# A change to a kernel

A Trainium2 kernel in raw Bass. Each change is traced through the code before it is run; then its result is given, and at the end why.

## The inputs

From the reference program:

~~~python
kernel_name = 'mk_adj_preln_d2_adj_r2_c246d4'
~~~

The reference program's inputs, by name, type and shape:

~~~text
x: float32 [32, 256, 512]
adj: float32 [256, 256]
L0_gnn_W_lang: float32 [512, 512]
L0_gnn_W_grav: float32 [512, 512]
L0_gnn_W_V: float32 [512, 512]
L0_gnn_W_O: float32 [512, 512]
L0_gnn_gate_logit: float32 []
L0_gnn_log_sigma: float32 []
L1_gnn_bias: float32 [512]
~~~

## The kernel

This version passes the check below. Parts that the changes do not touch are left out, as marked.

~~~python
from contextlib import ExitStack
import concourse.bass as bass
from concourse import mybir
F32 = mybir.dt.float32
F32R = mybir.dt.float32r
ALU = mybir.AluOpType
ACT = mybir.ActivationFunctionType
P = 128
LN_EPS = 1e-5
EPS = 1e-8
def adjacency_block(nc, x, adj, w_lang_t, w_grav_t, w_v, w_o_t, gate_logit, log_sigma, bias, out):
    B, N, D = x.shape
    DC = D // P
    NC = N // P
    GP = 2
    C = GP * NC
    PAIRS = B // GP
    assert (D, N) == (512, 256) and PAIRS % 2 == 0 and PAIRS >= 4 and DC == C == 4
    x_pairs = x.rearrange("(p g) (k r) d -> p r (g k) d", g=GP, r=P)
    out_pairs = out.rearrange("(p g) (k r) d -> p r (g k) d", g=GP, r=P)
    with ExitStack() as ctx:
        def sb(name, shape, dt=F32):
            return ctx.enter_context(nc.sbuf_tensor(name, shape, dt))
        def hi_lo(name, shape):
            return [sb(name + "_hi", shape, F32R), sb(name + "_lo", shape, F32R)]
        def sem(name):
            return ctx.enter_context(nc.semaphore(name))
        ring = [ctx.enter_context(nc.psum_tensor(f"ring{j}", [P, 512], F32)) for j in range(3)]
        rows = ctx.enter_context(nc.psum_tensor("rows", [P, GP, N], F32))
        gram_l = [ctx.enter_context(nc.psum_tensor(f"gram_l{b}", [P, NC, N], F32)) for b in range(GP)]
        gram_g = [ctx.enter_context(nc.psum_tensor(f"gram_g{b}", [P, NC, N], F32)) for b in range(GP)]
        k_turned = gram_l
        PLACES = [(name, j) for name in ("zl_lo", "zg_lo", "x1_ready", "v_lo") for j in range(4)]
        TURNS_AND_OUTPUTS = [("hT_lo", 0), ("hT_lo", 1), ("out_ready", 0), ("hT_lo", 2), ("out_ready", 1), ("hT_lo", 3),
                             ("out_ready", 2), ("out_ready", 3)]
        H_TURNED = {0: gram_l[0], 1: gram_l[1], 3: gram_l[0]}
        PLACES += [place for place in TURNS_AND_OUTPUTS if place[0] != "hT_lo" or place[1] not in H_TURNED]
        assert len(PLACES) % 3 == 0
        def place_of(name, j):
            return PLACES.index((name, j))
        ident = sb("ident", [P, P])
# ... lines 42 to 50 left out
        w_lang = hi_lo("w_lang", [P, DC, D])
# ... lines 52 to 56 left out
        hT = hi_lo("hT", [P, DC, C * P])
# ... lines 58 to 74 left out
        def col(name, n=C, dt=F32):
            return sb("c_" + name, [P, n], dt)
# ... lines 77 to 90 left out
        names = """wait_carrier ld_x_0 ld_x_1 ld_x_2 ld_x_3 x_moved ld_adj ld_small ld_lang_0 ld_lang_1 ld_lang_2 ld_lang_3 ld_grav ld_wv ld_wo st_out_0 st_out_1 st_out_2 st_out_3
            c_inexact mm_inexact c_ident c_ones c_mask c_adj2 c_exp c_col c_lang_hi c_lang_lo c_grav_hi c_grav_lo
            c_wv_hi c_wv_lo c_wo_hi c_wo_lo mm_wvo c_vo_hi c_vo_lo
            stat0 var0 rstd0 norm0 h_ready mm_t hT_hi hT_lo
            mm_zl zl_hi zl_lo mm_zg zg_hi zg_lo mm_v v_hi v_lo
            mm_gl blocks_l_out mm_fix_l fixed_l dg_l nrm_c rn_ready rn_split diag_l mm_bcl kl_mask kl_sum
            mm_gg blocks_g_out mm_fix_g fixed_g dg_g sq_split diag_g mm_bcg sqb y_lin y_dist kg_exp kg_sum
            col_l col_g kg_scaled k_ready mm_kt kT_hi kT_lo
            mm_o x1_ready stat1 var1 rstd1 norm1 h1_f h1_hi h1_lo x1_bias mm_l out_ready""".split()
        S = {n: sem(n) for n in names}
        def after(eng, name, per, p, n):
            value = per * p + n
            if isinstance(value, int) and value <= 0:
                return
            eng.wait_ge(S[name], value)
        def standing_alone(eng):
            eng.sem_inc(S["wait_carrier"], 1)
        f = lambda t: t.bitcast(F32)
        def pairs(eng, one_pair, last_pair):
            one_pair(0, 0, first=True)
            later_pairs(eng, one_pair, last_pair)
        def later_pairs(eng, one_pair, last_pair):
            with eng.Fori(0, (PAIRS - 2) // 2) as turn:
                one_pair(2 * turn + 1, 1)
                one_pair(2 * turn + 2, 0)
            last_pair()
        def ring_bank(name, j):
            if name == "hT_lo" and j in H_TURNED:
                return H_TURNED[j][:].rearrange("p k n -> p (k n)")
            return ring[place_of(name, j) % 3][:]
        LAST = PAIRS - 1
        flat = lambda bank: bank[:].rearrange("p k n -> p (k n)")
        LAST_BANKS = {
            ("x1_ready", 0): (flat(gram_g[0]), ("y_lin", GP, LAST, 1)),
            ("x1_ready", 1): (flat(gram_g[1]), ("y_lin", GP, LAST, 2)),
            ("x1_ready", 2): (flat(gram_l[0]), ("kT_lo", GP, LAST, 1)),
            ("x1_ready", 3): (flat(gram_l[1]), ("kT_lo", GP, LAST, 2)),
            ("out_ready", 0): (flat(rows), ("sqb", 1, LAST, 1)),
            ("out_ready", 1): (ring_bank("out_ready", 1), ("out_ready", C, LAST, 2)),
            ("out_ready", 2): (flat(gram_g[0]), ("x1_ready", C, LAST, 1)),
            ("out_ready", 3): (flat(gram_g[1]), ("x1_ready", C, LAST, 2)),
        }
        def is_last(q):
            return isinstance(q, int) and q == LAST
        def result_bank(name, j, q):
            return LAST_BANKS[name, j][0] if is_last(q) else ring_bank(name, j)
        def x1_of(q):
            return x_in[LAST % 2] if is_last(q) else x1
        def affine_h1(eng, q, cs=range(C), half=0):
            after(eng, "norm1", 1, q, half + 1)
            for c in cs:
                eng.tensor_scalar(h[:, c, :], x1_of(q)[:, c, :], rs1[:, c:c + 1], nm1[:, c:c + 1],
                                  ALU.mult, ALU.add).then_inc(S["h1_f"], 1)
        block = ctx.enter_context(nc.Block())
        @block.sync
        def _(sp):
            def load(p, par, c):
                sp.dma_start(x_in[par][:, c, :], x_pairs[p][:, c, :]).then_inc(S[f"ld_x_{c}"], 16)
            for c in range(C):
                load(0, 0, c)
            by_rows = lambda w: w.rearrange("(c r) e -> r c e", r=P)
            for j in range(DC):
                e = slice(j * P, (j + 1) * P)
                sp.dma_start(raw_lang[:, :, e], by_rows(w_lang_t)[:, :, e]).then_inc(S[f"ld_lang_{j}"], 16)
            sp.dma_start(raw_grav[:], by_rows(w_grav_t)).then_inc(S["ld_grav"], 16)
            sp.dma_start(raw_v[:], by_rows(w_v)).then_inc(S["ld_wv"], 16)
            sp.dma_start(adj_raw[:], by_rows(adj)).then_inc(S["ld_adj"], 16)
            sp.wait_ge(S["c_grav_lo"], 1)
            sp.dma_start(raw_o[:], by_rows(w_o_t)).then_inc(S["ld_wo"], 16)
            sp.wait_ge(S["c_wv_lo"], 1)
            for c in range(C):
                load(1, 1, c)
            def store(q, c):
                after(sp, "out_ready", C, q + 1, c + 1)
                sp.dma_start(out_pairs[q][:, c, :], x1_of(q)[:, c, :]).then_inc(S[f"st_out_{c}"], 16)
            def one_pair(p, par, first=False):
                if not first:
                    for c in range(C):
                        after(sp, "x_moved", C, p - 1, c + 1)
                        load(p + 1, 1 - par, c)
                    for c in range(C):
                        store(p - 1, c)
            def last_pair():
                for q in (LAST - 1, LAST):
                    for c in range(C):
                        store(q, c)
            pairs(sp, one_pair, last_pair)
            for c in range(C):
                sp.wait_ge(S[f"st_out_{c}"], 16 + 16 * PAIRS)
        @block.tensor
        def _(pe):
            def product(dst, lhs, rhs, terms, then=None, passes=((0, 0), (0, 1), (1, 0))):
                todo = [(lhs(a, t), rhs(b, t)) for t in range(terms) for a, b in passes]
                for n, (l, r) in enumerate(todo):
                    mm = pe.matmul(dst, l, r, start=(n == 0), stop=(n == len(todo) - 1))
                if then is not None:
                    mm.then_inc(S[then], 1)
            def bank(reader, j, p, prior=None):
                place = place_of(reader, j)
                name, j = PLACES[(place - 3) % len(PLACES)]
                ahead = {"hT_lo": 1, "x1_ready": -1}.get(name, 0)
                if prior is not None:
                    after(pe, *prior)
                else:
                    after(pe, name, 4, p + ahead - (place < 3), j + 1)
                return ring[place % 3][:]
            def turn_h_chunk(p, j, prior=None):
                if j == 0:
                    after(pe, "h_ready", C, p + 1, C)
                if j in H_TURNED:
                    if j == 3:
                        after(pe, "hT_lo", DC, p + 1, 1)
                    dst = ring_bank("hT_lo", j)
                else:
                    dst = bank("hT_lo", j, p, prior)
                for c in range(C):
                    mm = pe.transpose(dst[:, c * P:(c + 1) * P], h[:, c, j * P:(j + 1) * P], ident[:])
                mm.then_inc(S["mm_t"], 1)
            def project_z(p, reader, w, done, split=None):
                for j in range(DC):
                    dst = bank(reader, j, p)
                    if split is not None:
                        pe.wait_ge(S[split], j + 1)
                    product(dst, lambda a, t: w[a][:, t, j * P:(j + 1) * P], lambda b, t: hT[b][:, t, :], DC, done)
            def project_v(p, js, first):
                for j in js:
                    dst = bank("v_lo", j, p, ("c_vo_lo", 0, 0, DC) if first and j < 3 else None)
                    product(dst, lambda a, t: hT[a][:, t, j * P:(j + 1) * P], lambda b, t: w_vo[b][:, t, :], DC, "mm_v")
            def gram(dst, z, parts, b, done):
                c = NC * b
                product(dst[b][:, 0, :], lambda a, t: z[a][:, t, c * P:(c + 1) * P],
                        lambda a, t: z[a][:, t, b * N:(b + 1) * N], DC)
                for t in range(DC):
                    mm = pe.matmul(dst[b][:, 1, :], z[0][:, t, (c + 1) * P:(c + 2) * P],
                                   parts[:, :, t, (c + 1) * P:(c + 2) * P], start=(t == 0), stop=(t == DC - 1))
                mm.then_inc(S[done], 1)
            def grams_l(p):
                after(pe, "zl_lo", DC, p, DC)
                for b in range(GP):
                    if is_last(p) and b == 1:
                        after(pe, "kT_lo", GP, p - 1, 2)
                    gram(gram_l, zl, zl_parts, b, "mm_gl")
            def grams_g(p, bs=range(GP)):
                after(pe, "zg_lo", DC, p, DC)
                for b in bs:
                    after(pe, "y_lin", GP, p - 1, b + 1)
                    gram(gram_g, zg, zg_parts, b, "mm_gg")
            def mirror(p, dst, blocks, copied, done):
                for b in range(GP):
                    after(pe, copied, GP, p, b + 1)
                    pe.matmul(dst[b][:, 1, P:2 * P], blocks[:, b, 1, :], ident[:], is_transpose=True,
                              start=False, stop=True, skip_group_check=True)
                    pe.transpose(dst[b][:, 1, 0:P], blocks[:, b, 0, :], ident[:]).then_inc(S[done], 1)
            def spread(done):
                for a in range(2):
                    mm = pe.matmul(rows[:].rearrange("p a n -> p (a n)"), ones_r[:], diag[a][:].rearrange("p c r -> p (c r)"),
                                   start=(a == 0), stop=(a == 1))
                mm.then_inc(S[done], 1)
            def turn_k(q, bs=range(GP)):
                for b in bs:
                    after(pe, "k_ready", GP, q, b + 1)
                    for m in range(NC):
                        for k in range(NC):
                            mm = pe.transpose(k_turned[b][:, m, k * P:(k + 1) * P], kl[b][:, k, m * P:(m + 1) * P], ident[:])
                    mm.then_inc(S["mm_kt"], 1)
            def free_bank(name, j, p):
                if is_last(p) and (name, j) == ("out_ready", 3):
                    return bank(name, j, p, ("v_lo", C, p, 3))
                if not is_last(p - 1):
                    return bank(name, j, p)
                dst, read = LAST_BANKS[name, j]
                after(pe, *read)
                return dst
            def attend(p, js=range(C)):
                for j in js:
                    b, k = divmod(j, NC)
                    dst = free_bank("x1_ready", j, p)
                    after(pe, "kT_lo", GP, p - 1, b + 1)
                    product(dst, lambda a, t: kT[b][a][:, t, k * P:(k + 1) * P], lambda a, t: v[a][:, NC * b + t, :], NC, "mm_o")
            def convolve(p, j, passes):
                b, m = divmod(j, NC)
                dst = free_bank("out_ready", j, p)
                after(pe, "h1_lo", C, p - 1, NC * (b + 1))
                product(dst, lambda a, t: adj2[a][:, t, m * P:(m + 1) * P], lambda a, t: h1s[a][:, NC * b + t, :], NC, "mm_l", passes)
            def one_pair(p, par, first=False, passes=None):
                after(pe, "hT_lo", DC, p, DC)
                if first:
                    project_z(p, "zl_lo", w_lang, "mm_zl", "c_lang_lo")
                    pe.wait_ge(S["c_inexact"], 1)
                    pe.matmul(rows[:].rearrange("p a n -> p (a n)"), ones_r[:], inexact, start=True, stop=True).then_inc(S["mm_inexact"], 1)
                    pe.wait_ge(S["c_grav_lo"], 1)
                    project_z(p, "zg_lo", w_grav, "mm_zg")
                    pe.wait_ge(S["c_wv_lo"], 1)
                    pe.wait_ge(S["c_wo_lo"], 1)
                    for j in range(DC):
                        dst = bank("x1_ready", j, p, ("c_vo_lo", 0, 0, 1) if j == 3 else None)
                        product(dst, lambda a, t: wv_s[a][:, t, j * P:(j + 1) * P], lambda b, t: wo_s[b][:, t, :], DC, "mm_wvo")
                else:
                    project_z(p, "zl_lo", w_lang, "mm_zl")
                    turn_k(p - 1)
                    project_z(p, "zg_lo", w_grav, "mm_zg")
                    attend(p)
                grams_l(p)
                grams_g(p)
                mirror(p, gram_l, blocks_l, "blocks_l_out", "mm_fix_l")
                project_v(p, (0,), first)
                mirror(p, gram_g, blocks_g, "blocks_g_out", "mm_fix_g")
                project_v(p, (1,), first)
                if first:
                    pe.wait_ge(S["c_inexact"], 2)
                after(pe, "diag_l", 2, p, 2)
                spread("mm_bcl")
                project_v(p, (2,), first)
                after(pe, "kl_sum", C, p, C)
                after(pe, "diag_g", 2, p, 2)
                spread("mm_bcg")
                project_v(p, (3,), first)
                for name, j in TURNS_AND_OUTPUTS:
                    if name == "hT_lo":
                        turn_h_chunk(p, j)
                    elif not first:
                        convolve(p, j, passes)
            def last_pair(passes):
                after(pe, "hT_lo", DC, LAST, DC)
                project_z(LAST, "zl_lo", w_lang, "mm_zl")
                turn_k(LAST - 1)
                project_z(LAST, "zg_lo", w_grav, "mm_zg")
                attend(LAST, (0,))
                grams_l(LAST)
                attend(LAST, (1,))
                mirror(LAST, gram_l, blocks_l, "blocks_l_out", "mm_fix_l")
                grams_g(LAST, (0,))
                attend(LAST, (2,))
                grams_g(LAST, (1,))
                after(pe, "diag_l", 2, LAST, 2)
                spread("mm_bcl")
                mirror(LAST, gram_g, blocks_g, "blocks_g_out", "mm_fix_g")
                attend(LAST, (3,))
                project_v(LAST, (0,), False)
                after(pe, "kl_sum", C, LAST, C)
                after(pe, "diag_g", 2, LAST, 2)
                spread("mm_bcg")
                project_v(LAST, (1, 2, 3), False)
                turn_k(LAST)
                convolve(LAST, 0, passes)
                attend(PAIRS, (0, 1))
                convolve(LAST, 1, passes)
                attend(PAIRS, (2, 3))
                convolve(LAST, 2, passes)
                convolve(LAST, 3, passes)
                for j in range(C):
                    convolve(PAIRS, j, passes)
            pe.wait_ge(S["c_ident"], 2)
            for j in range(C):
                turn_h_chunk(-1, j)
            pe.wait_ge(S["c_ones"], 3)
            one_pair(0, 0, first=True)
            def later(passes):
                later_pairs(pe, lambda p, par: one_pair(p, par, passes=passes), lambda: last_pair(passes))
            pe.wait_ge(S["c_inexact"], 3)
            flag = pe.value_load(is_inexact[0:1, 0:1])
            with pe.If(flag == 0):
                later(((0, 0), (0, 1)))
            with pe.Else():
                later(((0, 0), (0, 1), (1, 0)))
        @block.scalar
        def _(act):
            def round_hi(dst, src, done):
                act.activation(dst, src, ACT.Copy).then_inc(S[done], 1)
            def split_hi(p, made, place, dst, done, js=range(4)):
                for j in js:
                    after(act, made, 4, p, j + 1)
                    round_hi(dst[0][:, j, :], ring_bank(place, j), done)
            def normalise_h(p, par):
                after(act, "norm0", 1, p, 1)
                after(act, "mm_t", DC, p - 1, DC)
                if not (isinstance(p, int) and p < 2):
                    after(act, "h1_lo", C, p - 2, C)
                for c in range(C):
                    act.activation(h[:, c, :], x_in[par][:, c, :], ACT.Relu, bias=nm0[:, c:c + 1],
                                   scale=rs0[:, c:c + 1]).then_inc(S["h_ready"], 1)
            def normalise_h1(q, cs=range(C), half=0):
                after(act, "norm1", 1, q, half + 1)
                if is_last(q):
                    after(act, "mm_l", C, q - 1, cs[-1] + 1)
                for c in cs:
                    h1 = dict(bias=nm1[:, c:c + 1], scale=rs1[:, c:c + 1])
                    act.activation(h1s[0][:, c, :], x1_of(q)[:, c, :], ACT.Relu, **h1).then_inc(S["h1_hi"], 1)
                    if is_last(q):
                        act.activation(h[:, c, :], x1_of(q)[:, c, :], ACT.Relu, **h1).then_inc(S["h1_f"], 1)
            def copy_blocks(p, g, blocks, made, done):
                for b in range(GP):
                    after(act, made, GP, p, b + 1)
                    act.activation(blocks[:, b].rearrange("p a n -> p (a n)"),
                                   g[b][:].rearrange("p k n -> p (k n)")[:, P:3 * P], ACT.Copy).then_inc(S[done], 1)
            def copy_sq_rows(p):
                after(act, "mm_bcg", 1, p, 1)
                act.activation(sq_b[:], rows[:], ACT.Copy).then_inc(S["sqb"], 1)
            def clamp_distance(q, b):
                after(act, "y_lin", GP, q, b + 1)
                for k in range(NC):
                    c = NC * b + k
                    act.activation(kg[b][:, k, :], kg[b][:, k, :], ACT.Relu, bias=sq[:, c:c + 1]).then_inc(S["y_dist"], 1)
            def gauss(q, b):
                after(act, "y_dist", C, q, NC * (b + 1))
                act.activation(kg[b][:], kg[b][:], ACT.Exp, scale=scal[:, NEG_INV:NEG_INV + 1]).then_inc(S["kg_exp"], 1)
            def scale_g(q, b):
                after(act, "col_g", 3 * GP, q, 3 * (b + 1))
                for k in range(NC):
                    c = NC * b + k
                    act.activation(kg[b][:, k, :], kg[b][:, k, :], ACT.Copy, scale=fac_g[:, c:c + 1]).then_inc(S["kg_scaled"], 1)
            def kernel_hi(q, bs=range(GP)):
                for b in bs:
                    after(act, "mm_kt", GP, q, b + 1)
                    round_hi(kT[b][0][:], k_turned[b][:], "kT_hi")
            normalise_h(0, 0)
            split_hi(0, "mm_t", "hT_lo", hT, "hT_hi")
            act.wait_ge(S["ld_small"], 48)
            act.activation(scal[:, E_GATE:E_GATE + 1], scal[:, GATE:GATE + 1], ACT.Exp, scale=-1.0).then_inc(S["c_exp"], 1)
            act.activation(scal[:, SIGMA:SIGMA + 1], scal[:, LSIG:LSIG + 1], ACT.Exp).then_inc(S["c_exp"], 1)
            act.wait_ge(S["ld_grav"], 16)
            round_hi(w_grav[0][:], raw_grav[:], "c_grav_hi")
            def second_half_k(p):
                q = p - 1
                gauss(q, 0)
                gauss(q, 1)
                split_hi(p, "mm_zl", "zl_lo", zl, "zl_hi", (0,))
                scale_g(q, 0)
                split_hi(p, "mm_zl", "zl_lo", zl, "zl_hi", (1,))
                scale_g(q, 1)
                split_hi(p, "mm_zl", "zl_lo", zl, "zl_hi", (2, 3))
                kernel_hi(q)
                split_hi(p, "mm_zg", "zg_lo", zg, "zg_hi")
                copy_blocks(p, gram_l, blocks_l, "mm_gl", "blocks_l_out")
            def one_pair(p, par, first=False):
                if first:
                    split_hi(p, "mm_zl", "zl_lo", zl, "zl_hi", (0, 1))
                    act.wait_ge(S["ld_wv"], 16)
                    round_hi(wv_s[0][:], raw_v[:], "c_wv_hi")
                    split_hi(p, "mm_zl", "zl_lo", zl, "zl_hi", (2, 3))
                    act.wait_ge(S["ld_wo"], 16)
                    round_hi(wo_s[0][:], raw_o[:], "c_wo_hi")
                    split_hi(p, "mm_zg", "zg_lo", zg, "zg_hi")
                    split_hi(0, "mm_wvo", "x1_ready", w_vo, "c_vo_hi")
                    copy_blocks(p, gram_l, blocks_l, "mm_gl", "blocks_l_out")
                    copy_blocks(p, gram_g, blocks_g, "mm_gg", "blocks_g_out")
                else:
                    second_half_k(p)
                    normalise_h1(p - 1)
                    copy_blocks(p, gram_g, blocks_g, "mm_gg", "blocks_g_out")
                split_hi(p, "mm_v", "v_lo", v, "v_hi", (0, 1))
                normalise_h(p + 1, 1 - par)
                split_hi(p, "mm_v", "v_lo", v, "v_hi", (2,))
                copy_sq_rows(p)
                split_hi(p, "mm_v", "v_lo", v, "v_hi", (3,))
                split_hi(p + 1, "mm_t", "hT_lo", hT, "hT_hi")
            def last_pair():
                second_half_k(LAST)
                copy_blocks(LAST, gram_g, blocks_g, "mm_gg", "blocks_g_out")
                split_hi(LAST, "mm_v", "v_lo", v, "v_hi", (0,))
                copy_sq_rows(LAST)
                for b in range(GP):
                    clamp_distance(LAST, b)
                    gauss(LAST, b)
                split_hi(LAST, "mm_v", "v_lo", v, "v_hi", (1,))
                normalise_h1(LAST - 1, (0,))
                scale_g(LAST, 0)
                split_hi(LAST, "mm_v", "v_lo", v, "v_hi", (2,))
                scale_g(LAST, 1)
                normalise_h1(LAST - 1, (1,))
                split_hi(LAST, "mm_v", "v_lo", v, "v_hi", (3,))
                kernel_hi(LAST)
                normalise_h1(LAST - 1, (2, 3))
                for b in range(GP):
                    normalise_h1(LAST, (NC * b, NC * b + 1), half=b)
            pairs(act, one_pair, last_pair)
        @block.vector
        def _(dve):
            def rest_lo(dst, src, hi, done):
                dve.tensor_tensor(dst, src, f(hi), ALU.subtract).then_inc(S[done], 1)
            def split_lo(p, made, place, dst, done, js=range(4)):
                for j in js:
                    after(dve, made, 4, p, j + 1)
                    rest_lo(dst[1][:, j, :], ring_bank(place, j), dst[0][:, j, :], done)
            def statistics(src, st, made, cs):
                for c in cs:
                    dve.bn_stats(st[:, c, :], src[:, c, :]).then_inc(S[made], 1)
            def load_statistics(p, par, cs):
                for c in cs:
                    after(dve, f"ld_x_{c}", 16, p, 16)
                    statistics(x_in[par], st0, "stat0", (c,))
            def mean_variance(p, st, mv, made, var, cs=range(C)):
                after(dve, made, C, p, cs[-1] + 1)
                standing_alone(dve)
                for c in cs:
                    dve.bn_aggr(mv[:, c, :], st[:, c, :]).then_inc(S[var], 1)
            def shift(p, mv, rs, nm, rstd, norm, cs=range(C), half=0):
                after(dve, rstd, 2, p, 2 * half + 2)
                at = slice(cs[0], cs[-1] + 1)
                dve.scalar_tensor_tensor(out=nm[:, at], in0=mv[:, at, 0], scalar=-1.0, in1=rs[:, at],
                                         op0=ALU.mult, op1=ALU.mult).then_inc(S[norm], 1)
            def complete(p, g, blocks, made, done):
                for b in range(GP):
                    after(dve, made, GP, p, b + 1)
                    block_11 = g[b][:, 1, P:2 * P]
                    dve.tensor_tensor(block_11, block_11, blocks[:, b, 1, :], ALU.add).then_inc(S[done], 1)
            def diagonals(p, kind, g, dst, made, done):
                for b in range(GP):
                    after(dve, made, GP, p, b + 1)
                    for k in range(NC):
                        c = NC * b + k
                        dve.tensor_tensor_reduce(unused[:, kind, c, :], g[b][:, k, k * P:(k + 1) * P], ident[:], 1.0, 0.0,
                                                 ALU.mult, ALU.add, dst[:, c:c + 1]).then_inc(S[done], 1)
            def mask_cosine(p, b):
                dve.scalar_tensor_tensor(out=kl[b][:], in0=gram_l[b][:], scalar=0.0, in1=mask[:],
                                         op0=ALU.max, op1=ALU.mult).then_inc(S["kl_mask"], 1)
            def sum_cosine(p):
                after(dve, "mm_bcl", 1, p, 1)
                for c in range(C):
                    b, k = divmod(c, NC)
                    after(dve, "kl_mask", GP, p, b + 1)
                    dve.tensor_tensor_reduce(kl[b][:, k, :], kl[b][:, k, :], rows[:, b, :], 1.0, 0.0,
                                             ALU.mult, ALU.add, sum_l[:, c:c + 1]).then_inc(S["kl_sum"], 1)
            def factor_l(p):
                n = 4
                after(dve, "kl_sum", C, p, C)
                dve.tensor_tensor(deg_l[:], rn[:], sum_l[:], ALU.mult).then_inc(S["col_l"], 1)
                after(dve, "col_l", n, p, 1)
                dve.tensor_scalar(degc_l[:], deg_l[:], EPS, None, ALU.max).then_inc(S["col_l"], 1)
                after(dve, "col_l", n, p, 2)
                dve.reciprocal(inv_l[:], degc_l[:]).then_inc(S["col_l"], 1)
                after(dve, "col_l", n, p, 3)
                dve.scalar_tensor_tensor(out=fac_l[:], in0=inv_l[:], scalar=scal[:, W_L:W_L + 1], in1=rn[:],
                                         op0=ALU.mult, op1=ALU.mult).then_inc(S["col_l"], 1)
# ... lines 525 to 536 left out
            def sum_gauss(q, b):
# ... lines 538 to 544 left out
                after(dve, "kg_sum", C, q, NC * (b + 1))
                dve.tensor_scalar(degc_g[:, cs], sum_g[:, cs], EPS, None, ALU.max).then_inc(S["col_g"], 1)
                after(dve, "col_g", n, q, 3 * b + 1)
                dve.reciprocal(inv_g[:, cs], degc_g[:, cs]).then_inc(S["col_g"], 1)
                after(dve, "col_g", n, q, 3 * b + 2)
                dve.tensor_scalar(fac_g[:, cs], inv_g[:, cs], scal[:, W_G:W_G + 1], None, ALU.mult).then_inc(S["col_g"], 1)
            def mix(q, b):
                after(dve, "col_l", 4, q, 4)
                for k in range(NC):
                    c = NC * b + k
                    after(dve, "kg_scaled", C, q, c + 1)
                    ins = dve.scalar_tensor_tensor(out=kl[b][:, k, :], in0=kl[b][:, k, :], scalar=fac_l[:, c:c + 1],
                                                   in1=kg[b][:, k, :], op0=ALU.mult, op1=ALU.add)
                ins.then_inc(S["k_ready"], 1)
            def kernel_lo(q, bs=range(GP)):
                for b in bs:
                    after(dve, "kT_hi", GP, q, b + 1)
                    rest_lo(kT[b][1][:], k_turned[b][:], kT[b][0][:], "kT_lo")
            def residual(q, cs=range(C)):
                x1 = x1_of(q)
                for c in cs:
                    after(dve, "mm_o", C, q, c + 1)
                    if not is_last(q):
                        after(dve, "x_moved", C, q, c + 1)
                    dve.tensor_tensor(x1[:, c, :], x1[:, c, :], result_bank("x1_ready", c, q), ALU.add).then_inc(S["x1_ready"], 1)
                    after(dve, "x1_ready", C, q, c + 1)
                    statistics(x1, st1, "stat1", (c,))
            def split_h1(q, cs=range(C)):
                for c in cs:
                    after(dve, "h1_f", C, q, c + 1)
                    after(dve, "h1_hi", C, q, c + 1)
                    dve.scalar_tensor_tensor(out=h1s[1][:, c, :], in0=h[:, c, :], scalar=0.0, in1=f(h1s[0][:, c, :]),
                                             op0=ALU.max, op1=ALU.subtract).then_inc(S["h1_lo"], 1)
            def finish(q, cs=range(C)):
                x1 = x1_of(q)
                for c in cs:
                    after(dve, "x1_bias", C, q, c + 1)
                    after(dve, "mm_l", C, q, c + 1)
                    dve.tensor_tensor(x1[:, c, :], x1[:, c, :], result_bank("out_ready", c, q), ALU.add).then_inc(S["out_ready"], 1)
# ... lines 584 to 589 left out
            dve.tensor_copy(ones_r[:], ones[:]).then_inc(S["c_ones"], 1)
            for c in range(C):
                dve.wait_ge(S[f"ld_x_{c}"], 16)
                statistics(x_in[0], st0, "stat0", (c,))
            mean_variance(0, st0, mv0, "stat0", "var0")
            shift(0, mv0, rs0, nm0, "rstd0", "norm0")
            for j in range(DC):
                e = slice(j * P, (j + 1) * P)
                dve.wait_ge(S[f"ld_lang_{j}"], 16)
                dve.tensor_copy(w_lang[0][:, :, e], raw_lang[:, :, e]).then_inc(S["c_lang_hi"], 1)
                dve.wait_ge(S["c_lang_hi"], j + 1)
                rest_lo(w_lang[1][:, :, e], raw_lang[:, :, e], w_lang[0][:, :, e], "c_lang_lo")
            split_lo(0, "hT_hi", "hT_lo", hT, "hT_lo")
            dve.wait_ge(S["c_grav_hi"], 1)
            rest_lo(w_grav[1][:], raw_grav[:], w_grav[0][:], "c_grav_lo")
            dve.wait_ge(S["ld_adj"], 16)
            squares = blocks_g[:].rearrange("p b a n -> p b (a n)")
            dve.tensor_tensor(squares, adj_raw[:], adj_raw[:], ALU.mult).then_inc(S["c_adj2"], 1)
            dve.wait_ge(S["c_adj2"], 1)
            dve.tensor_copy(adj2[0][:], squares).then_inc(S["c_adj2"], 1)
            dve.wait_ge(S["c_adj2"], 2)
            rest_lo(adj2[1][:], squares, adj2[0][:], "c_adj2")
            dve.wait_ge(S["c_adj2"], 3)
            dve.tensor_scalar(inexact, f(adj2[1][:]).rearrange("p k n -> p (k n)"), 0.0, None, ALU.not_equal).then_inc(S["c_inexact"], 1)
            s = lambda i: scal[:, i:i + 1]
            dve.wait_ge(S["c_exp"], 2)
            steps = [
                lambda: dve.tensor_scalar(s(DEN), s(E_GATE), 1.0, None, ALU.add),
                lambda: dve.reciprocal(s(W_L), s(DEN)),
                lambda: dve.tensor_scalar(s(W_G), s(W_L), -1.0, 1.0, ALU.mult, ALU.add),
                lambda: dve.scalar_tensor_tensor(out=s(TWO_S2), in0=s(SIGMA), scalar=2.0, in1=s(SIGMA), op0=ALU.mult, op1=ALU.mult),
                lambda: dve.reciprocal(s(INV), s(TWO_S2)),
                lambda: dve.tensor_scalar(s(NEG_INV), s(INV), -1.0, None, ALU.mult),
            ]
            for n, step in enumerate(steps):
                step().then_inc(S["c_col"], 1)
                dve.wait_ge(S["c_col"], n + 1)
            def second_half_k(p):
                q = p - 1
                distance(q, 0)
                distance(q, 1)
                split_lo(p, "zl_hi", "zl_lo", zl, "zl_lo", (0,))
                sum_gauss(q, 0)
                sum_gauss(q, 1)
                split_lo(p, "zl_hi", "zl_lo", zl, "zl_lo", (1,))
                mix(q, 0)
                mix(q, 1)
                split_lo(p, "zl_hi", "zl_lo", zl, "zl_lo", (2, 3))
                kernel_lo(q)
            def one_pair(p, par, first=False):
                q = p - 1
                if first:
                    split_lo(p, "zl_hi", "zl_lo", zl, "zl_lo", (0, 1))
                    dve.wait_ge(S["c_wv_hi"], 1)
                    rest_lo(wv_s[1][:], raw_v[:], wv_s[0][:], "c_wv_lo")
                    split_lo(p, "zl_hi", "zl_lo", zl, "zl_lo", (2, 3))
                    dve.wait_ge(S["mm_inexact"], 1)
                    dve.tensor_reduce(most_inexact[:], rows[0:1].rearrange("p a n -> p (a n)"), mybir.AxisListType.X,
                                      ALU.max).then_inc(S["c_inexact"], 1)
                    dve.wait_ge(S["c_inexact"], 2)
                    dve.tensor_copy(is_inexact[:], most_inexact[:]).then_inc(S["c_inexact"], 1)
                    dve.wait_ge(S["c_wo_hi"], 1)
                    rest_lo(wo_s[1][:], raw_o[:], wo_s[0][:], "c_wo_lo")
                    split_lo(p, "zg_hi", "zg_lo", zg, "zg_lo")
                    split_lo(0, "c_vo_hi", "x1_ready", w_vo, "c_vo_lo")
                    load_statistics(1, 1, range(C))
                    mean_variance(1, st0, mv0, "stat0", "var0")
                    shift(1, mv0, rs0, nm0, "rstd0", "norm0")
                    dve.wait_ge(S["c_mask"], 2)
                else:
                    second_half_k(p)
                    split_lo(p, "zg_hi", "zg_lo", zg, "zg_lo", (0, 1))
                    load_statistics(p + 1, 1 - par, (0, 1))
                    split_lo(p, "zg_hi", "zg_lo", zg, "zg_lo", (2,))
                    load_statistics(p + 1, 1 - par, (2, 3))
                    mean_variance(p + 1, st0, mv0, "stat0", "var0")
                    split_lo(p, "zg_hi", "zg_lo", zg, "zg_lo", (3,))
                    shift(p + 1, mv0, rs0, nm0, "rstd0", "norm0")
                    residual(q)
                    mean_variance(q, st1, mv1, "stat1", "var1")
                    shift(q, mv1, rs1, nm1, "rstd1", "norm1")
                    affine_h1(dve, q)
                    split_h1(q, (0,))
                complete(p, gram_l, blocks_l, "mm_fix_l", "fixed_l")
                diagonals(p, 0, gram_l, nrm2, "fixed_l", "dg_l")
                if not first:
                    split_h1(q, (1,))
                for b in range(GP):
                    mask_cosine(p, b)
                complete(p, gram_g, blocks_g, "mm_fix_g", "fixed_g")
                diagonals(p, 1, gram_g, sq, "fixed_g", "dg_g")
                if not first:
                    split_h1(q, (2, 3))
                split_lo(p, "v_hi", "v_lo", v, "v_lo", (0,))
                sum_cosine(p)
                split_lo(p, "v_hi", "v_lo", v, "v_lo", (1,))
                factor_l(p)
                split_lo(p, "v_hi", "v_lo", v, "v_lo", (2,))
                split_lo(p, "v_hi", "v_lo", v, "v_lo", (3,))
                for name, j in TURNS_AND_OUTPUTS:
                    if name == "hT_lo":
                        split_lo(p + 1, "hT_hi", "hT_lo", hT, "hT_lo", (j,))
                    elif not first:
                        finish(q, (j,))
            def last_pair():
                before = LAST - 1
                v_lo = lambda j: split_lo(LAST, "v_hi", "v_lo", v, "v_lo", (j,))
                second_half_k(LAST)
                split_lo(LAST, "zg_hi", "zg_lo", zg, "zg_lo")
                residual(before, (0,))
                complete(LAST, gram_l, blocks_l, "mm_fix_l", "fixed_l")
                diagonals(LAST, 0, gram_l, nrm2, "fixed_l", "dg_l")
                residual(before, (1,))
                mask_cosine(LAST, 0)
                residual(before, (2,))
                complete(LAST, gram_g, blocks_g, "mm_fix_g", "fixed_g")
                diagonals(LAST, 1, gram_g, sq, "fixed_g", "dg_g")
                mask_cosine(LAST, 1)
                sum_cosine(LAST)
                residual(before, (3,))
                distance(LAST, 0)
                distance(LAST, 1)
                mean_variance(before, st1, mv1, "stat1", "var1")
                factor_l(LAST)
                v_lo(0)
                shift(before, mv1, rs1, nm1, "rstd1", "norm1")
                sum_gauss(LAST, 0)
                v_lo(1)
                sum_gauss(LAST, 1)
                mix(LAST, 0)
                mix(LAST, 1)
                split_h1(before, (0, 1))
                kernel_lo(LAST)
                v_lo(2)
                v_lo(3)
                split_h1(before, (2, 3))
                residual(LAST, (0, 1))
                mean_variance(LAST, st1, mv1, "stat1", "var1", (0, 1))
                finish(before, (0,))
                residual(LAST, (2,))
                shift(LAST, mv1, rs1, nm1, "rstd1", "norm1", (0, 1), 0)
                residual(LAST, (3,))
                mean_variance(LAST, st1, mv1, "stat1", "var1", (2, 3))
                split_h1(LAST, (0,))
                finish(before, (1,))
                split_h1(LAST, (1,))
                shift(LAST, mv1, rs1, nm1, "rstd1", "norm1", (2, 3), 1)
                finish(before, (2, 3))
                split_h1(LAST, (2, 3))
                finish(LAST)
            pairs(dve, one_pair, last_pair)
        @block.gpsimd
        def _(pool):
            def rstd(p, mv, ve, rs, var, done, cs=range(C), half=0):
                at = slice(cs[0], cs[-1] + 1)
                after(pool, var, C, p, cs[-1] + 1)
                standing_alone(pool)
                pool.tensor_scalar(ve[:, at], mv[:, at, 1], LN_EPS, None, ALU.add).then_inc(S[done], 1)
                after(pool, done, 2, p, 2 * half + 1)
                pool.tensor_tensor(rs[:, at], ve[:, at], neg_half[:, at], ALU.pow).then_inc(S[done], 1)
            def diagonal_tiles(p, src, parts, split, done, tiles_used, pair):
                standing_alone(pool)
                pool.tensor_copy(parts[0][:], src[:]).then_inc(S[split], 1)
                after(pool, split, 2, p, 1)
                pool.tensor_tensor(parts[1][:], src[:], f(parts[0][:]), ALU.subtract).then_inc(S[split], 1)
                after(pool, tiles_used, 1, pair, 1)
                for a in range(2):
                    after(pool, split, 2, p, a + 1)
                    pool.tensor_tensor(diag[a][:], ident[:].unsqueeze(1).broadcast_to([P, C, P]),
                                       f(parts[a][:]).unsqueeze(2).broadcast_to([P, C, P]), ALU.mult).then_inc(S[done], 1)
            def add_bias(q, cs=range(C)):
                x1 = x1_of(q)
                for c in cs:
                    after(pool, "h1_lo", C, q, c + 1)
                    pool.tensor_tensor(x1[:, c, :], x1[:, c, :], bias_b[:], ALU.add).then_inc(S["x1_bias"], 1)
            def inverse_norms(p):
                after(pool, "dg_l", C, p, C)
                standing_alone(pool)
                pool.tensor_scalar(nrm2c[:], nrm2[:], EPS * EPS, None, ALU.max).then_inc(S["nrm_c"], 1)
                after(pool, "nrm_c", 1, p, 1)
                after(pool, "col_l", 4, p - 1, 4)
                pool.tensor_tensor(rn[:], nrm2c[:], neg_half[:], ALU.pow).then_inc(S["rn_ready"], 1)
                after(pool, "rn_ready", 1, p, 1)
                diagonal_tiles(p, rn, rn_s, "rn_split", "diag_l", "mm_bcg", p - 1)
            def square_norms(p):
                after(pool, "dg_g", C, p, C)
                diagonal_tiles(p, sq, sq_s, "sq_split", "diag_g", "mm_bcl", p)
            def move_x(q, par):
                for c in range(C):
                    after(pool, f"st_out_{c}", 16, q, 16)
                    if c == 0:
                        after(pool, "h_ready", C, q, C)
                    standing_alone(pool)
                    pool.tensor_copy(x1[:, c, :], x_in[par][:, c, :]).then_inc(S["x_moved"], 1)
            pool.dma_start(scal[:, GATE:GATE + 1], gate_logit.to_broadcast([P, 1])).then_inc(S["ld_small"], 16)
            pool.dma_start(scal[:, LSIG:LSIG + 1], log_sigma.to_broadcast([P, 1])).then_inc(S["ld_small"], 16)
            pool.dma_start(bias_b[:], bias.unsqueeze(0).broadcast_to([P, D])).then_inc(S["ld_small"], 16)
            pool.memset(ident[:], 0.0).then_inc(S["c_ident"], 1)
            pool.wait_ge(S["c_ident"], 1)
            pool.affine_select(out=ident[:], in_=ident[:], compare_op=ALU.not_equal, fill=1.0, base=0,
# ... lines 790 to 793 left out
            for k in range(NC):
                pool.affine_select(out=mask[:, k, :], in_=adj_raw[:, k, :], compare_op=ALU.not_equal, fill=0.0,
                                   base=k * P, pattern=[[-1, N]], channel_multiplier=1).then_inc(S["c_mask"], 1)
            def one_pair(p, par, first=False):
                q = p - 1
                if not first:
                    move_x(q, 1 - par)
                rstd(p + 1, mv0, ve0, rs0, "var0", "rstd0")
                if not first:
                    rstd(q, mv1, ve1, rs1, "var1", "rstd1")
                inverse_norms(p)
                square_norms(p)
                if not first:
                    add_bias(q)
            def last_pair():
                before = LAST - 1
                move_x(before, 0)
                inverse_norms(LAST)
                square_norms(LAST)
                rstd(before, mv1, ve1, rs1, "var1", "rstd1")
                affine_h1(pool, before)
                add_bias(before)
                for b in range(GP):
                    rstd(LAST, mv1, ve1, rs1, "var1", "rstd1", (NC * b, NC * b + 1), half=b)
                add_bias(LAST)
            pairs(pool, one_pair, last_pair)
def kernel(**inputs):
# ... lines 821 to 836 left out
    args = [nc.dram_tensor("in_" + name, a.shape, F32, kind="ExternalInput").ap() for name, a in arrays.items()]
    out = nc.dram_tensor("out", arrays["x"].shape, F32, kind="ExternalOutput").ap()
# ... lines 839 to 842 left out
~~~

## The check

Each version is built for the chip and then run in the instruction-level simulator with its race detector on. The run must end, and the outputs must be finite and agree with the reference within bounds. A version can fail by a data race, a semaphore race, a deadlock, NaN or inf, wrong values, a read of memory that it has not written, or a refusal by the build. The simulator fills memory that was never written with NaN and refuses most reads of bytes that still belong to an earlier tile.

## Change 1, to the kernel above

~~~diff
--- before.py
+++ after.py
@@ -118,6 +118,8 @@
             if name == "hT_lo" and j in H_TURNED:
                 return H_TURNED[j][:].rearrange("p k n -> p (k n)")
             return ring[place_of(name, j) % 3][:]
+        def first_bank(name, j):
+            return ring_bank("v_lo", 1) if (name, j) == ("hT_lo", 3) else ring_bank(name, j)
         LAST = PAIRS - 1
         flat = lambda bank: bank[:].rearrange("p k n -> p (k n)")
         LAST_BANKS = {
@@ -179,10 +181,13 @@
                 sp.wait_ge(S[f"st_out_{c}"], 16 + 16 * PAIRS)
         @block.tensor
         def _(pe):
-            def product(dst, lhs, rhs, terms, then=None, passes=((0, 0), (0, 1), (1, 0))):
-                todo = [(lhs(a, t), rhs(b, t)) for t in range(terms) for a, b in passes]
-                for n, (l, r) in enumerate(todo):
-                    mm = pe.matmul(dst, l, r, start=(n == 0), stop=(n == len(todo) - 1))
+            def product(dst, lhs, rhs, terms, then=None, passes=((0, 0), (0, 1), (1, 0)), term_ready=None):
+                for t in range(terms):
+                    if term_ready is not None:
+                        term_ready(t)
+                    for a, b in passes:
+                        mm = pe.matmul(dst, lhs(a, t), rhs(b, t), start=(t == 0 and (a, b) == passes[0]),
+                                       stop=(t == terms - 1 and (a, b) == passes[-1]))
                 if then is not None:
                     mm.then_inc(S[then], 1)
             def bank(reader, j, p, prior=None):
@@ -194,7 +199,7 @@
                 else:
                     after(pe, name, 4, p + ahead - (place < 3), j + 1)
                 return ring[place % 3][:]
-            def turn_h_chunk(p, j, prior=None):
+            def turn_h_chunk(p, j):
                 if j == 0:
                     after(pe, "h_ready", C, p + 1, C)
                 if j in H_TURNED:
@@ -202,16 +207,24 @@
                         after(pe, "hT_lo", DC, p + 1, 1)
                     dst = ring_bank("hT_lo", j)
                 else:
-                    dst = bank("hT_lo", j, p, prior)
+                    dst = bank("hT_lo", j, p)
                 for c in range(C):
                     mm = pe.transpose(dst[:, c * P:(c + 1) * P], h[:, c, j * P:(j + 1) * P], ident[:])
                 mm.then_inc(S["mm_t"], 1)
-            def project_z(p, reader, w, done, split=None):
+            def turn_h_by_rows(p):
+                for c in range(C):
+                    pe.wait_ge(S["h_ready"], C * p + c + 1)
+                    for j in range(DC):
+                        mm = pe.transpose(first_bank("hT_lo", j)[:, c * P:(c + 1) * P], h[:, c, j * P:(j + 1) * P], ident[:])
+                        if c == C - 1:
+                            mm.then_inc(S["mm_t"], 1)
+            def project_z(p, reader, w, done, split=None, h_parts=False):
                 for j in range(DC):
                     dst = bank(reader, j, p)
                     if split is not None:
                         pe.wait_ge(S[split], j + 1)
-                    product(dst, lambda a, t: w[a][:, t, j * P:(j + 1) * P], lambda b, t: hT[b][:, t, :], DC, done)
+                    product(dst, lambda a, t: w[a][:, t, j * P:(j + 1) * P], lambda b, t: hT[b][:, t, :], DC, done,
+                            term_ready=(lambda t: after(pe, "hT_lo", DC, p, t + 1)) if h_parts and j == 0 else None)
             def project_v(p, js, first):
                 for j in js:
                     dst = bank("v_lo", j, p, ("c_vo_lo", 0, 0, DC) if first and j < 3 else None)
@@ -273,9 +286,8 @@
                 after(pe, "h1_lo", C, p - 1, NC * (b + 1))
                 product(dst, lambda a, t: adj2[a][:, t, m * P:(m + 1) * P], lambda a, t: h1s[a][:, NC * b + t, :], NC, "mm_l", passes)
             def one_pair(p, par, first=False, passes=None):
-                after(pe, "hT_lo", DC, p, DC)
                 if first:
-                    project_z(p, "zl_lo", w_lang, "mm_zl", "c_lang_lo")
+                    project_z(p, "zl_lo", w_lang, "mm_zl", "c_lang_lo", h_parts=True)
                     pe.wait_ge(S["c_inexact"], 1)
                     pe.matmul(rows[:].rearrange("p a n -> p (a n)"), ones_r[:], inexact, start=True, stop=True).then_inc(S["mm_inexact"], 1)
                     pe.wait_ge(S["c_grav_lo"], 1)
@@ -286,7 +298,7 @@
                         dst = bank("x1_ready", j, p, ("c_vo_lo", 0, 0, 1) if j == 3 else None)
                         product(dst, lambda a, t: wv_s[a][:, t, j * P:(j + 1) * P], lambda b, t: wo_s[b][:, t, :], DC, "mm_wvo")
                 else:
-                    project_z(p, "zl_lo", w_lang, "mm_zl")
+                    project_z(p, "zl_lo", w_lang, "mm_zl", h_parts=True)
                     turn_k(p - 1)
                     project_z(p, "zg_lo", w_grav, "mm_zg")
                     attend(p)
@@ -304,15 +316,19 @@
                 after(pe, "kl_sum", C, p, C)
                 after(pe, "diag_g", 2, p, 2)
                 spread("mm_bcg")
+                if first:
+                    after(pe, "v_lo", C, p, 3)
+                    turn_h_by_rows(p + 1)
+                    project_v(p, (3,), first)
+                    return
                 project_v(p, (3,), first)
                 for name, j in TURNS_AND_OUTPUTS:
                     if name == "hT_lo":
                         turn_h_chunk(p, j)
-                    elif not first:
+                    else:
                         convolve(p, j, passes)
             def last_pair(passes):
-                after(pe, "hT_lo", DC, LAST, DC)
-                project_z(LAST, "zl_lo", w_lang, "mm_zl")
+                project_z(LAST, "zl_lo", w_lang, "mm_zl", h_parts=True)
                 turn_k(LAST - 1)
                 project_z(LAST, "zg_lo", w_grav, "mm_zg")
                 attend(LAST, (0,))
@@ -341,8 +357,7 @@
                 for j in range(C):
                     convolve(PAIRS, j, passes)
             pe.wait_ge(S["c_ident"], 2)
-            for j in range(C):
-                turn_h_chunk(-1, j)
+            turn_h_by_rows(0)
             pe.wait_ge(S["c_ones"], 3)
             one_pair(0, 0, first=True)
             def later(passes):
@@ -357,10 +372,10 @@
         def _(act):
             def round_hi(dst, src, done):
                 act.activation(dst, src, ACT.Copy).then_inc(S[done], 1)
-            def split_hi(p, made, place, dst, done, js=range(4)):
+            def split_hi(p, made, place, dst, done, js=range(4), bank=ring_bank):
                 for j in js:
                     after(act, made, 4, p, j + 1)
-                    round_hi(dst[0][:, j, :], ring_bank(place, j), done)
+                    round_hi(dst[0][:, j, :], bank(place, j), done)
             def normalise_h(p, par):
                 after(act, "norm0", 1, p, 1)
                 after(act, "mm_t", DC, p - 1, DC)
@@ -404,7 +419,7 @@
                     after(act, "mm_kt", GP, q, b + 1)
                     round_hi(kT[b][0][:], k_turned[b][:], "kT_hi")
             normalise_h(0, 0)
-            split_hi(0, "mm_t", "hT_lo", hT, "hT_hi")
+            split_hi(0, "mm_t", "hT_lo", hT, "hT_hi", bank=first_bank)
             act.wait_ge(S["ld_small"], 48)
             act.activation(scal[:, E_GATE:E_GATE + 1], scal[:, GATE:GATE + 1], ACT.Exp, scale=-1.0).then_inc(S["c_exp"], 1)
             act.activation(scal[:, SIGMA:SIGMA + 1], scal[:, LSIG:LSIG + 1], ACT.Exp).then_inc(S["c_exp"], 1)
@@ -443,7 +458,7 @@
                 split_hi(p, "mm_v", "v_lo", v, "v_hi", (2,))
                 copy_sq_rows(p)
                 split_hi(p, "mm_v", "v_lo", v, "v_hi", (3,))
-                split_hi(p + 1, "mm_t", "hT_lo", hT, "hT_hi")
+                split_hi(p + 1, "mm_t", "hT_lo", hT, "hT_hi", bank=first_bank if first else ring_bank)
             def last_pair():
                 second_half_k(LAST)
                 copy_blocks(LAST, gram_g, blocks_g, "mm_gg", "blocks_g_out")
@@ -468,10 +483,10 @@
         def _(dve):
             def rest_lo(dst, src, hi, done):
                 dve.tensor_tensor(dst, src, f(hi), ALU.subtract).then_inc(S[done], 1)
-            def split_lo(p, made, place, dst, done, js=range(4)):
+            def split_lo(p, made, place, dst, done, js=range(4), bank=ring_bank):
                 for j in js:
                     after(dve, made, 4, p, j + 1)
-                    rest_lo(dst[1][:, j, :], ring_bank(place, j), dst[0][:, j, :], done)
+                    rest_lo(dst[1][:, j, :], bank(place, j), dst[0][:, j, :], done)
             def statistics(src, st, made, cs):
                 for c in cs:
                     dve.bn_stats(st[:, c, :], src[:, c, :]).then_inc(S[made], 1)
@@ -599,7 +614,7 @@
                 dve.tensor_copy(w_lang[0][:, :, e], raw_lang[:, :, e]).then_inc(S["c_lang_hi"], 1)
                 dve.wait_ge(S["c_lang_hi"], j + 1)
                 rest_lo(w_lang[1][:, :, e], raw_lang[:, :, e], w_lang[0][:, :, e], "c_lang_lo")
-            split_lo(0, "hT_hi", "hT_lo", hT, "hT_lo")
+            split_lo(0, "hT_hi", "hT_lo", hT, "hT_lo", bank=first_bank)
             dve.wait_ge(S["c_grav_hi"], 1)
             rest_lo(w_grav[1][:], raw_grav[:], w_grav[0][:], "c_grav_lo")
             dve.wait_ge(S["ld_adj"], 16)
@@ -686,10 +701,13 @@
                 factor_l(p)
                 split_lo(p, "v_hi", "v_lo", v, "v_lo", (2,))
                 split_lo(p, "v_hi", "v_lo", v, "v_lo", (3,))
+                if first:
+                    split_lo(p + 1, "hT_hi", "hT_lo", hT, "hT_lo", bank=first_bank)
+                    return
                 for name, j in TURNS_AND_OUTPUTS:
                     if name == "hT_lo":
                         split_lo(p + 1, "hT_hi", "hT_lo", hT, "hT_lo", (j,))
-                    elif not first:
+                    else:
                         finish(q, (j,))
             def last_pair():
                 before = LAST - 1
~~~

### Trace

1. The hunks, in order.
- `first_bank` is new: `("hT_lo", 3)` goes to `ring_bank("v_lo", 1)`, everything else to `ring_bank`.
- `product` is rewritten as nested loops over `t` and `passes`, with an optional `term_ready(t)`.
- `turn_h_chunk` loses `prior`. `turn_h_by_rows` is new: it waits on `h_ready` per row chunk, writes four banks, and increments `mm_t` at the last chunk.
- `project_z` gains `h_parts`: waits on `hT_lo` per term for `j == 0`.
- PE `one_pair` and `last_pair` lose `after(pe, "hT_lo", DC, p, DC)` at the top.
- In the first pair, PE waits `v_lo` for 3, turns h of pair 1 by rows, then runs `project_v(3)` and returns.
- The prologue uses `turn_h_by_rows(0)`.
- ACT `split_hi` and DVE `split_lo` gain `bank`; pairs 0 and 1 of hT use `first_bank`. DVE's first pair returns after hT.

2. Bank numbers. `PLACES` has zl at 0-3, zg at 4-7, x1_ready at 8-11, v_lo at 12-15, then out 0 at 16, hT 2 at 17, out 1 at 18, out 2 at 19, out 3 at 20. The total is 21. Modulo 3: zl is rings 0,1,2,0; v is 0,1,2,0; hT 2 is ring 2; out 0..3 are 1,0,1,2. So `first_bank` gives gram_l[0], gram_l[1], ring 2, ring 1: four distinct banks, none of them ring 0.

3. Is `product` the same sequence? The old list ran t outermost and passes inside; the new loops do too. `start` holds only at t = 0 with `passes[0]`, `stop` only at the last t with `passes[-1]`. The pairs inside each tuple are distinct, including the two-pass convolve form, so exactly one start and one stop appear. The lambdas run at once, so their `j` is current. Same matmuls, same flags.

4. Prologue, pair 0. `turn_h_by_rows(0)` waits `h_ready` 1,2,3,4; `normalise_h(0, 0)` increments once per chunk. Row c reads `h[:, c, ...]`, while ACT may be writing chunk c+1: disjoint bytes. At c = 3 the increments come after j = 0,1,2,3, so `mm_t` = j+1 means bank j has all four column blocks, since the Trainium skill states in its tensor engine page that matmuls start and complete in program order. ACT may read gram_l[0] while PE still writes gram_l[1], ring 2 and ring 1; these are different banks, so no collision. ACT, via `bank=first_bank`, and DVE, likewise, read the banks written. The old chunk-3 wait for `hT_lo` 1 existed because chunk 3 shared gram_l[0] with chunk 0; it no longer does.

5. Pair 0, zl. `bank("zl_lo", 0, 0)` computes out_ready with 4·(-1)+2 = -2, so no wait; ring 0 is untouched by the prologue. Then `c_lang_lo` ≥ 1, then `hT_lo` ≥ 1,2,3,4 before terms 0..3. Term t reads `hT[b][:, t, :]`, and DVE increment t+1 follows its write of `dst[1][:, t, :]` and its wait on `hT_hi` t+1, so both halves are covered. Could zl 1 (ring 1) overwrite hT 3 or zl 2 (ring 2) overwrite hT 2 before they are read? Their own bank waits are negative here. The matmuls of j = 0, earlier on the same queue, already stood behind `hT_lo` ≥ 4, which implies all DVE reads and, through `hT_hi`, all ACT reads. No deadlock arises: DVE makes `c_lang_lo` and then hT, neither waiting on zl.

6. Pair 0, end. After `spread("mm_bcg")` PE waits `v_lo` ≥ 3, then turns pair 1.
- Ring 2 last held v 2, ring 1 last held v 1; `v_lo` 3 covers DVE's reads and, through `v_hi`, ACT's.
- gram_l was read by `diagonals`, `mask_cosine` and `copy_blocks`. PE has waited `kl_sum` 4, and `sum_cosine` waits `kl_mask` for both b; diagonals led to `diag_l`; the block copies precede `complete`. Free.
- `h_ready` is awaited at 5..8. `normalise_h(1)` increments to 8 after `mm_t` ≥ 4, that is after every pair 0 transpose.

7. Does the new order hang? PE now holds `project_v(3)` behind `h_ready` 8 and `v_lo` 3. ACT order is v 0, v 1, `normalise_h(1)`, v 2, sq rows, v 3, hT. h needs `norm0` of pair 1, made by DVE's `shift(1, ...)` in its first-pair preamble with Pool's `rstd(1)`; neither needs v 3. v 2 needs `mm_v` 3, already issued; sq rows need `mm_bcg`, already issued. DVE reaches v 2 after `factor_l`, which needs only `kl_sum` and constants. Every wait is met by work ahead of it.

8. The riskiest point: `mm_t` 5 now comes before `project_v(3)`, which still reads hT of pair 0. Formerly that product preceded the transposes, so `mm_t` ordered the overwrite of hT. Can ACT overwrite `hT[0]` too soon? ACT's program has `split_hi(p, "mm_v", ..., (3,))` before the hT split, and it waits `mm_v` ≥ 4, incremented by the last matmul of that product. DVE writes `hT[1]` only after `hT_hi` ≥ 5, issued later by ACT, and after its own v 3 split that waits `v_hi` 4. That overwrite is ordered.

9. `project_v(3)` writes ring 0 (place 15); `bank` waits `v_lo` ≥ 1, the reader of v 0. ACT and DVE meanwhile read hT banks, none of them ring 0.

10. Pair 1 start without the top wait. zl 0 writes ring 0, last read by v 3. `bank` asks out_ready ≥ 4·0+2. The stores' `q + 1` suggests the counter starts offset by 4 (left-out lines, not guessed at), so this may protect nothing. Before the first matmul, though, `term_ready(0)` waits `hT_lo` ≥ 5. DVE's v 3 read is its instruction just before hT 0; VectorE is strict FIFO, and hT 0 waits `hT_hi` 5, which ACT posts after `mm_v` 4. ACT's ring 0 read preceded `v_hi` 4. Is FIFO completion enough? The removed wait for `hT_lo` 8 drew on that DVE order too; the new one is merely nearer, and both are in-order PSUM-to-SBUF subtracts of equal size. zl 1 and zl 2 in rings 1 and 2 come after terms that waited `hT_lo` 8, clearing `first_bank`'s hT 3 and hT 2.

11. A middle pair, p = 2. Ring 0 was out 1: out_ready ≥ 4·1+2 = 6. DVE `finish` counts consistently with the store's `q + 1`. Ring 1 waits out 2, ring 2 out 3. hT 2 sits in ring 2 and is read before `hT_lo` 11, while zl 2 comes after term 3's `hT_lo` 12. DVE's order hT 0, hT 1, out 0, hT 2, out 1, hT 3, out 2, out 3 meets PE's zl waits in any order, as all transposes and convolutions are already issued. `turn_k` writes gram_l only after zl, behind `hT_lo` 12. `last_pair` runs the same with p = LAST.

12. h overwritten in pair 1: `affine_h1` on DVE follows its wait on `hT_hi` 8, hence `mm_t` 8. `normalise_h(2)` waits `mm_t` 8. Counts remain four per pair.

13. Forecast. No fault was found. The riskiest new access is hT of pair 1 written after early transposes, closed by ACT's wait on `mm_v` 4; next is zl 0 on ring 0, closed by `hT_lo` 5. A pass is expected.

Verdict before the run: it passes the check (chance of passing: 88 in 100).

### Result

The version passed the check.

## Why change 1 passed

A near version failed with a data race:

~~~text
RaceCondition: Single-core race (core 0)
READ(hT_hi) without proper synchronization with prior op WRITE(hT_hi) which is Activation instruction #39, but this READ is only synchronized with Activation instructions through #38.
Prior Instruction I-2900 : ACT Activation wait:S[mm_t]>=6 out=[dt.float32r@hT_hi_set+512:[[2048, 128], [1, 512]]] in=[dt.float32@gram_l1_set:[[512, 128], [1, 512]], 0, 1, 0] func=ActivationFunctionType.Copy  update:S[hT_hi]++1
[cut]
~~~

From that version to this one (the hunks that bear on the fault; 6 others are left out):

~~~diff
--- before.py
+++ after.py
@@ -212,17 +212,21 @@
                     mm = pe.transpose(dst[:, c * P:(c + 1) * P], h[:, c, j * P:(j + 1) * P], ident[:])
                 mm.then_inc(S["mm_t"], 1)
-            def project_z(p, reader, w, done, split=None):
+            def turn_h_by_rows(p):
+                for c in range(C):
+                    pe.wait_ge(S["h_ready"], C * p + c + 1)
+                    for j in range(DC):
+                        mm = pe.transpose(first_bank("hT_lo", j)[:, c * P:(c + 1) * P], h[:, c, j * P:(j + 1) * P], ident[:])
+                        if c == C - 1:
+                            mm.then_inc(S["mm_t"], 1)
+            def project_z(p, reader, w, done, split=None, h_parts=False):
                 for j in range(DC):
                     dst = bank(reader, j, p)
                     if split is not None:
                         pe.wait_ge(S[split], j + 1)
-                    product(dst, lambda a, t: w[a][:, t, j * P:(j + 1) * P], lambda b, t: hT[b][:, t, :], DC, done)
+                    product(dst, lambda a, t: w[a][:, t, j * P:(j + 1) * P], lambda b, t: hT[b][:, t, :], DC, done,
+                            term_ready=(lambda t: after(pe, "hT_lo", DC, p, t + 1)) if h_parts and j == 0 else None)
             def project_v(p, js, first):
                 for j in js:
-                    if first and j == 3:
-                        after(pe, "hT_lo", DC, p + 1, 1)
-                        dst = first_bank("v_lo", j)
-                    else:
-                        dst = bank("v_lo", j, p, ("c_vo_lo", 0, 0, DC) if first else None)
+                    dst = bank("v_lo", j, p, ("c_vo_lo", 0, 0, DC) if first and j < 3 else None)
                     product(dst, lambda a, t: hT[a][:, t, j * P:(j + 1) * P], lambda b, t: w_vo[b][:, t, :], DC, "mm_v")
             def gram(dst, z, parts, b, done):
@@ -314,18 +317,17 @@
                 after(pe, "diag_g", 2, p, 2)
                 spread("mm_bcg")
-                if not first:
+                if first:
+                    after(pe, "v_lo", C, p, 3)
+                    turn_h_by_rows(p + 1)
                     project_v(p, (3,), first)
+                    return
+                project_v(p, (3,), first)
                 for name, j in TURNS_AND_OUTPUTS:
                     if name == "hT_lo":
-                        if first and j == 2:
-                            after(pe, "v_lo", C, p, 3)
-                        turn_h_chunk(p, j, first)
-                    elif not first:
+                        turn_h_chunk(p, j)
+                    else:
                         convolve(p, j, passes)
-                if first:
-                    project_v(p, (3,), first)
             def last_pair(passes):
-                after(pe, "hT_lo", DC, LAST, DC)
-                project_z(LAST, "zl_lo", w_lang, "mm_zl")
+                project_z(LAST, "zl_lo", w_lang, "mm_zl", h_parts=True)
                 turn_k(LAST - 1)
                 project_z(LAST, "zg_lo", w_grav, "mm_zg")
@@ -461,10 +458,6 @@
                 split_hi(p, "mm_v", "v_lo", v, "v_hi", (2,))
                 copy_sq_rows(p)
-                if first:
-                    split_hi(p + 1, "mm_t", "hT_lo", hT, "hT_hi", bank=first_bank)
-                    split_hi(p, "mm_v", "v_lo", v, "v_hi", (3,), bank=first_bank)
-                else:
-                    split_hi(p, "mm_v", "v_lo", v, "v_hi", (3,))
-                    split_hi(p + 1, "mm_t", "hT_lo", hT, "hT_hi")
+                split_hi(p, "mm_v", "v_lo", v, "v_hi", (3,))
+                split_hi(p + 1, "mm_t", "hT_lo", hT, "hT_hi", bank=first_bank if first else ring_bank)
             def last_pair():
                 second_half_k(LAST)
@@ -708,9 +701,8 @@
                 factor_l(p)
                 split_lo(p, "v_hi", "v_lo", v, "v_lo", (2,))
+                split_lo(p, "v_hi", "v_lo", v, "v_lo", (3,))
                 if first:
                     split_lo(p + 1, "hT_hi", "hT_lo", hT, "hT_lo", bank=first_bank)
-                    split_lo(p, "v_hi", "v_lo", v, "v_lo", (3,), bank=first_bank)
                     return
-                split_lo(p, "v_hi", "v_lo", v, "v_lo", (3,))
                 for name, j in TURNS_AND_OUTPUTS:
                     if name == "hT_lo":
~~~

The weakest place is `hT`, which holds one pair. In the first pair PE issues `turn_h_by_rows(p + 1)` before `project_v(p, (3,), first)`, so `mm_t` reaches 8 while that product has still to read pair 0's `hT`. What keeps `hT` intact is ACT's order: `split_hi(p, "mm_v", "v_lo", v, "v_hi", (3,))` waits for `mm_v` ≥ 4, posted by the product's last matmul, and only then comes the split of pair 1's `hT`. DVE writes `hT[1]` after `hT_hi` ≥ 5, so it follows too.

The near version had those two splits the other way round on both engines, and put v 3 after all the transposes behind `after(pe, "hT_lo", DC, p + 1, 1)`, a wait for 5. The named write waits `S[mm_t]>=6`, reads `gram_l1` and writes `hT_hi_set+512`: chunk 1 of pair 1. A wait for `hT_lo` 5 covers chunk 0 only, which fits "only synchronized with Activation instructions through #38". The cut message does not name the reader; likely it is v 3's matmul. By program order it would also take pair 1's chunk 0 for pair 0's (values not run).

The deciding rule, from the code and the message: a buffer's last reader on another engine must be waited for before the overwrite.

The trace in hindsight. The forecast was right. Step 8 decided it, closing the `hT` overwrite with `mm_v` 4.

Step 5, "Their own bank waits are negative here": zl 1 gives -1, but zl 2 gives 4·(-1)+4 = 0; neither emits a wait.
Step 7, "needs only kl_sum and constants": `factor_l` also reads `rn`, made ahead of it, and waits for `col_l` 1, 2 and 3, which its own earlier instructions post.
Step 9, "ACT and DVE meanwhile read hT banks": both reach those banks only after v 3's splits, hence after `mm_v` 4.

Step 10 inferred an `out_ready` offset of 4 from `q + 1`; the lines that would set it are left out. The pass settles its ring 0 doubt for the checker, not for the chip.

To carry over. When the next pair's transposes are moved ahead of a product that still reads the single-buffered operand, check that each engine overwriting that operand first waits, itself or through another engine's count, for the product's completion; a wait for one chunk does not cover the chunks after it.
